# A change to a kernel

A Trainium2 kernel in raw Bass. Each change is traced through the code before it is run; then its result is given, and at the end why.

## The inputs

From the reference program:

~~~python
kernel_name = 'mk_adaln_d1_jaxref_r8_71baa8'
_drawn_inputs = setup_inputs
def setup_inputs(seed: int=0):
    np.random.seed(seed)
    _w = jnp.asarray
    def _L0_attn_setup():
        import jax, jax.numpy as jnp
        import numpy as np
        HIDDEN = 256
        KEY = 256
        EPS = 1e-05
        key = jax.random.key(seed)
        k1, k2, k3 = jax.random.split(key, 3)
        B, S = (4, 256)
        x = jax.random.normal(k1, (B, S, HIDDEN), dtype=jnp.float32)
        bq = 1.0 / np.sqrt(HIDDEN)
        qkv = jax.random.uniform(k2, (HIDDEN, KEY * 3), minval=-bq, maxval=bq, dtype=jnp.float32)
        bo = 1.0 / np.sqrt(KEY)
        o_proj = jax.random.uniform(k3, (KEY, HIDDEN), minval=-bo, maxval=bo, dtype=jnp.float32)
        gamma = jnp.ones((HIDDEN,), dtype=jnp.float32)
        beta = jnp.zeros((HIDDEN,), dtype=jnp.float32)
        return {'x': x, 'qkv': qkv, 'o_proj': o_proj, 'gamma': gamma, 'beta': beta}
    _L0_attn_in = _L0_attn_setup()
    def _L0_ffn_setup():
        import jax, jax.numpy as jnp
        import numpy as np
        TOP_K = 4
        key = jax.random.key(seed)
        ks = jax.random.split(key, 8)
        B, S, D, E, H, HS = (2, 256, 256, 16, 128, 512)
        scaled = lambda k, shape, fan: jax.random.normal(k, shape, jnp.float32) * fan ** (-0.5)
        return {'x': jax.random.normal(ks[0], (B, S, D), jnp.float32), 'w_router': scaled(ks[1], (D, E), D), 'we1': scaled(ks[2], (E, D, H), D), 'we3': scaled(ks[3], (E, D, H), D), 'we2': scaled(ks[4], (E, H, D), H), 'ws1': scaled(ks[5], (D, HS), D), 'ws3': scaled(ks[6], (D, HS), D), 'ws2': scaled(ks[7], (HS, D), HS)}
    _L0_ffn_in = _L0_ffn_setup()
    _L0_c = _w((lambda *s: np.random.randn(*s).astype(np.float32) * 0.05)(2, 256))
    _L0_wmod = _w((lambda *s: np.random.randn(*s).astype(np.float32) * 0.05)(256, 6 * 256) * 256 ** (-0.5))
    _d = {'L0_attn_x': _L0_attn_in['x'], 'L0_attn_qkv': _L0_attn_in['qkv'], 'L0_attn_o_proj': _L0_attn_in['o_proj'], 'L0_attn_gamma': _L0_attn_in['gamma'], 'L0_attn_beta': _L0_attn_in['beta'], 'L0_ffn_w_router': _L0_ffn_in['w_router'], 'L0_ffn_we1': _L0_ffn_in['we1'], 'L0_ffn_we3': _L0_ffn_in['we3'], 'L0_ffn_we2': _L0_ffn_in['we2'], 'L0_ffn_ws1': _L0_ffn_in['ws1'], 'L0_ffn_ws3': _L0_ffn_in['ws3'], 'L0_ffn_ws2': _L0_ffn_in['ws2'], 'L0_c': _L0_c, 'L0_wmod': _L0_wmod}
    _x0 = _d['L0_attn_x']
    _d['L0_attn_x'] = jax.random.normal(jax.random.fold_in(jax.random.key(seed), 1), (2, 1024, 256), dtype=_x0.dtype)
    del _x0
    return _d
def setup_inputs(seed=0):
    import zlib
    import numpy as np
    out = dict(_drawn_inputs(seed))
    spreads = {'L0_attn_gamma': (1.0, 0.6), 'L0_attn_beta': (0.0, 0.8)}
    factors = {'L0_attn_qkv': 5.127,
     'L0_attn_o_proj': 5.288,
     'L0_ffn_w_router': 3.585,
     'L0_ffn_we1': 3.366,
     'L0_ffn_we3': 3.273,
     'L0_ffn_we2': 3.227,
     'L0_ffn_ws1': 7.321,
     'L0_ffn_ws3': 6.899,
     'L0_ffn_ws2': 6.845}
    for name, (base, spread) in spreads.items():
        noise = np.random.default_rng([zlib.crc32(name.encode()), seed]).standard_normal(out[name].shape)
        drawn = base * np.exp(spread * noise) if base else spread * noise
        out[name] = jnp.asarray(drawn.astype(out[name].dtype))
    for name, factor in factors.items():
        out[name] = (out[name] * factor).astype(out[name].dtype)
    return out
~~~

## The kernel

This version passes the check below. Parts that the changes do not touch are left out, as marked.

~~~python
from contextlib import ExitStack
import concourse.bass as bass
from concourse import mybir
F32 = mybir.dt.float32
F32R = mybir.dt.float32r
ALU = mybir.AluOpType
ACT = mybir.ActivationFunctionType
AX = mybir.AxisListType
P = 128
D = 256
DC = D // P
B, S = 2, 1024
T = B * S
NT = S // P
TILES = B * NT
E = 16
TOPK = 4
H = 128
HS = 512
SH = HS // H
EX = SH + E
TB = 512
NB = T // TB
BT = TB // P
EPS = 1e-5
BANK = 512
MASKED = -1e30
GATE_FLOOR = 0.25
W1, W3, W2, WX = 0, D, 2 * D, 3 * D
UN = 4
NG = EX // UN
PEELED = 3
FIRST = -5
LAST = TILES
KEY_SLOTS = NT + 2
SPLIT_MM = 3
EARLY, MID = 11, 16
def slot_of(t):
    return t if t < KEY_SLOTS else t - KEY_SLOTS
def key_runs(first, end):
    runs = []
    for t in range(first, end):
        if runs and slot_of(t) == runs[-1][1] + runs[-1][2]:
            runs[-1][2] += 1
        else:
            runs.append([t - first, slot_of(t), 1])
    return runs
def units_of(t):
    row, i = divmod(t, NT)
    first = row * UNITS + (i if i < BT else BT + 2 * (i - BT))
    return [(first + n // BT, n, min(BT, i + 1 - n)) for n in range(0, i + 1, BT)]
UNITS = BT + 2 * (NT - BT)
PT_RING = 3
ROUTE = NT + 3
def tile_of_unit(u):
    row, v = divmod(u, UNITS)
    return row * NT + (v if v < BT else BT + (v - BT) // 2)
R_SHIFTED = NT + 1
R_ROW = R_SHIFTED + 15
def adaln_block(nc, x, qkv, o_proj, gamma, beta, w_router, we1, we3, we2, ws1, ws3, ws2, c_in, wmod, out):
    cw_dram = nc.dram_tensor("cw_rows", (EX, T), F32, kind="Internal").ap()
    ctx = ExitStack()
    with ctx:
        def sb(name, shape, dt=F32):
            return ctx.enter_context(nc.sbuf_tensor(name, shape, dt))
        def sem(name):
            return ctx.enter_context(nc.semaphore(name))
        w_raw = sb("w_raw", [P, EX, WX])
        h2T_hi = sb("h2T_hi", [P, DC, T], F32R)
        h2T_lo = sb("h2T_lo", [P, DC, T], F32R)
# ... lines 71 to 73 left out
        gate_b = sb("gate_b", [P, NB, D])
# ... lines 75 to 94 left out
        def r_part(at, n):
            return rpool[:, at:at + n]
        KS = KEY_SLOTS * P
        V_HI, Q_HI, V_LO, Q_LO = 0, KEY_SLOTS * D, KEY_SLOTS * D + 2 * D, 2 * KEY_SLOTS * D + 2 * D
# ... lines 99 to 110 left out
        def vq(v0, q0, t):
            at = v0 + slot_of(t) * D
            apart = q0 + t % 2 * D - at
            return r_part(at, 2 * apart).rearrange("p (two x) -> p two x", two=2)[:, :, 0:D]
# ... lines 115 to 117 left out
        G_HI, G_LO = V_HI + (NT - 2) * D, V_LO + (NT - 2) * D
# ... lines 119 to 121 left out
        def f_part(at, n):
            return fpool[:, at:at + n]
# ... lines 124 to 145 left out
        h2f = stage[:, 2048:2560].rearrange("p (s c t) -> p s c t", s=2, c=DC)
# ... lines 147 to 155 left out
        ps = ctx.enter_context(nc.psum_tensor("ps", [P, 8, BANK], F32))
        X0, Y0, Y1, TR = 4, 6, 7, 6
        def score_banks(t):
            return ps[:, 2 * (t % 2):2 * (t % 2) + 2, :].rearrange("p b n -> p (b n)")[:, 0:(t % NT + 1) * P]
        def pv_out(t):
            if t == TILES - 1:
                return ps[:, Y1, 0:D]
            if NT <= t < NT + 2:
                return ps[:, 2 * (t % 2), BANK - D:BANK]
            return ps[:, 2 * (t % 2) + 1, 0:D]
# ... lines 166 to 176 left out
        s_const, s_ones, s_siluc, s_silub, s_gt, s_wt_mm, s_wt_a, s_wt_d = (sem(n) for n in (
            "const", "ones", "siluc", "silub", "gate_chain", "wT_mm", "wT_act", "wT_dve"))
        s_mod1_mm, s_ga_mm, s_cols_mm, s_gb_mm = (sem(n) for n in ("mod1_mm", "gate_a_mm", "mod_cols_mm", "gate_b_mm"))
        s_mod1, s_ga_raw, s_ga, s_cols, s_gb_raw = (sem(n) for n in (
            "mod1", "gate_a_raw", "gate_a", "mod_cols", "gate_b_raw"))
        s_gb = sem("gate_b")
        s_wr0 = sem("router_pad_zeroed")
        s_table, s_eps = sem("act_table"), sem("eps")
# ... lines 185 to 188 left out
        tl = {n: sem("t_" + n) for n in (
            "bn1", "stat1", "u", "h", "bn2", "stat2", "xlo", "negmax", "vqlo", "ptlo", "rinv", "x1", "bn3", "stat3",
            "hlo",
            "eps1", "rstd1", "eps2", "rstd2", "shift2", "rmul", "resid", "eps3", "rstd3", "shift3", "z2",
            "xT", "vq", "scores", "pT", "h2T", "pv",
            "xn", "xf", "xhi", "exp", "vqhi", "pthi", "h2f", "hhi")}
        def done(eng, stage_, t):
            if t >= 0:
                eng.wait_ge(tl[stage_], t + 1)
# ... lines 198 to 206 left out
        def load_weights(eng, first, end, sem_):
            for c in range(DC):
                rows = slice(c * P, (c + 1) * P)
                for w, at in ((we1, W1), (we3, W3)):
                    eng.dma_start(w_raw[:, first:end, at + c * P:at + (c + 1) * P],
                                  w[first - SH:end - SH, rows, :].rearrange("e p h -> p e h")).then_inc(sem_, 16)
            eng.dma_start(w_raw[:, first:end, W2:WX],
                          we2[first - SH:end - SH].rearrange("e p d -> p e d")).then_inc(sem_, 16)
        block = ctx.enter_context(nc.Block())
        @block.sync
        def _(sp):
            with nc.allow_non_contiguous_dma(reason="small column loads"):
                sp.dma_start(cols[:, 2:2 + B, :], c_in.rearrange("b (c p) -> p b c", p=P)).then_inc(s_ld_c, 16)
            def token_tile(t):
                done(sp, "resid", t - 4)
                sp.dma_start(x_in[:, t % 4, :], x_t[t // NT, t % NT]).then_inc(s_x[t % 4], 16)
# ... lines 223 to 248 left out
            sp.wait_ge(s_cols_mm, 1)
            sp.wait_ge(s_gb_mm, 2)
            load_weights(sp, MID, EX, s_ld_w2)
            for t in range(10, TILES):
                token_tile(t)
            def weights(b, e, k, n):
                if not (isinstance(n, int) and n < 2):
                    sp.wait_ge(s_g, n - 2 + 1)
                row = cw_dram[e:e + 1, :] if isinstance(e, int) else cw_dram[bass.ds(e, 1), :]
                cut = row[:, b * TB:(b + 1) * TB] if isinstance(b, int) else row[:, bass.ds(b * TB, TB)]
                sp.dma_start(cwb[:, k % 2, :], cut.broadcast_to((P, TB))).then_inc(s_cwb[k % 2], 16)
            def store(b):
                sp.wait_ge(s_final, b + 1)
                dst = out_t[b] if isinstance(b, int) else out_t[bass.ds(b, 1)].rearrange("a p t d -> (a p) t d")
                sp.dma_start(dst, y_out).then_inc(s_out, 16)
            def group(b, g):
                for k in range(UN):
                    e = g * UN + k
                    weights(b, e, k, b * EX + e)
# ... lines 268 to 276 left out
            done(sp, "pT", B * UNITS - 1)
            done(sp, "hlo", TILES - 1)
            load_weights(sp, EARLY, MID, s_ld_w3)
            sp.wait_ge(s_cwst, 16)
# ... lines 281 to 302 left out
            sp.wait_ge(s_out, 16 * (NB + 1))
        @block.gpsimd
        def _(pool):
            nc.gpsimd.memset(eps[:], EPS).then_inc(s_eps, 1)
            nc.gpsimd.memset(ident[:], 1.0).then_inc(s_const, 1)
            nc.gpsimd.memset(mask_raw, 0.0).then_inc(s_const, 1)
            nc.gpsimd.memset(minus_half[:], -0.5).then_inc(s_const, 1)
            nc.gpsimd.memset(shared_row[:], 1.0 / (TOPK + 1)).then_inc(s_const, 1)
            nc.gpsimd.memset(wr_raw, 0.0).then_inc(s_wr0, 1)
            pool.wait_ge(s_const, 4)
            pool.wait_ge(s_eps, 1)
            nc.gpsimd.affine_select(out=ident[:], in_=ident[:], compare_op=ALU.is_equal, fill=0.0, base=0,
                                    pattern=[[-1, P]], channel_multiplier=1).then_inc(s_const, 1)
            nc.gpsimd.affine_select(out=mask_raw, in_=mask_raw, compare_op=ALU.is_ge, fill=MASKED,
                                    base=0, pattern=[[-1, P]], channel_multiplier=1).then_inc(s_const, 1)
            def inverse_std(n, t, read_by):
                v, r = veps[:, n - 1, t % 4:t % 4 + 1], rstd[:, n - 1, t % 4:t % 4 + 1]
                done(pool, f"stat{n}", t)
                nc.gpsimd.tensor_tensor(v, mv[:, n - 1, t % 4, 1:2], eps[:], ALU.add).then_inc(tl[f"eps{n}"], 1)
                done(pool, f"eps{n}", t)
                done(pool, read_by, t - 4)
                nc.gpsimd.tensor_tensor(r, v, minus_half[:], ALU.pow).then_inc(tl[f"rstd{n}"], 1)
            def mean_shift(n, t):
                done(pool, f"rstd{n}", t)
                nc.gpsimd.tensor_scalar(shift[:, n - 1, t % 4:t % 4 + 1], mv[:, n - 1, t % 4, 0:1],
                                        rstd[:, n - 1, t % 4:t % 4 + 1], -1.0, ALU.mult, ALU.mult
                                        ).then_inc(tl[f"shift{n}"], 1)
            def norm_of_h(t):
                inverse_std(2, t, "xn")
                mean_shift(2, t)
            def residual(t):
                done(pool, "h", t)
                if t % NT == 0:
                    pool.wait_ge(s_ga, t // NT + 1)
                nc.gpsimd.tensor_tensor(x1[:, t, :], h[:, t % 2, :], mod[:, t // NT, 2 * D:3 * D], ALU.mult
                                        ).then_inc(tl["rmul"], 1)
                done(pool, "rmul", t)
                nc.gpsimd.tensor_tensor(x1[:, t, :], x1[:, t, :], x_in[:, t % 4, :], ALU.add
                                        ).then_inc(tl["resid"], 1)
            def norm2(t):
                inverse_std(3, t, "z2")
                mean_shift(3, t)
                done(pool, "shift3", t)
                done(pool, "h2T", t - 2)
                nc.gpsimd.tensor_scalar(z2[:, t % 2, :], x1[:, t, :], rstd[:, 2, t % 4:t % 4 + 1],
                                        shift[:, 2, t % 4:t % 4 + 1], ALU.mult, ALU.add).then_inc(tl["z2"], 1)
            def split_lo(e, k, n):
                pool.wait_ge(s_whi, n + 1)
                src = w_raw[:, e, :] if isinstance(e, int) else w_raw[:, bass.ds(e, 1), :].rearrange("p a w -> p (a w)")
                pool.nop(nofuse=True)
                nc.gpsimd.tensor_tensor(w_lo[k], src, w_hi[k].bitcast(F32), ALU.subtract
                                        ).then_inc(s_wlo, 1)
            for s in range(FIRST, LAST + 1):
                if 0 <= s - 2:
                    norm2(s - 2)
                if s == LAST - 1:
                    split_lo(0, 0, 0)
                    split_lo(1, 1, 1)
                if s == LAST:
                    split_lo(2, 2, 2)
                    split_lo(3, 3, 3)
                if 0 <= s + 3 < TILES:
                    residual(s + 3)
                if s + 5 < TILES:
                    inverse_std(1, s + 5, "h")
                if 0 <= s + 4 < TILES:
                    norm_of_h(s + 4)
            def finish(b):
                pool.wait_ge(s_gated, b + 1)
                x1_b = (x1[:, b * BT:(b + 1) * BT, :] if isinstance(b, int)
                        else x1[:, bass.ds(b * BT, BT), :])
                pool.nop(nofuse=True)
                nc.gpsimd.tensor_tensor(y_out, y_out, x1_b, ALU.add).then_inc(s_final, 1)
            def group(b, g, static=False, last=False):
                for k in range(UN):
                    e = g * UN + k + 2
                    if static and e >= EX:
                        if not last:
                            split_lo(e - EX, (k + 2) % UN, b * EX + e)
                    else:
                        split_lo(e, (k + 2) % UN, b * EX + e)
            def rest(b, first=1, last=False):
                with pool.Fori(first, NG - 1) as g:
                    group(b, g)
                group(b, NG - 1, static=True, last=last)
            norm2(TILES - 1)
            for n in range(UN, UN + 2):
                split_lo(n, n % UN, n)
            group(0, 1, static=True)
            rest(0, first=2)
            group(1, 0, static=True)
            finish(0)
            with pool.Fori(1, NB - 1) as b:
                rest(b)
                group(b + 1, 0, static=True)
                finish(b)
            rest(NB - 1, last=True)
            pool.wait_ge(s_gated, NB)
            nc.gpsimd.tensor_tensor(y_out[:, 0:BT // 2, :], y_out[:, 0:BT // 2, :],
                                    x1[:, TILES - BT:TILES - BT // 2, :], ALU.add).then_inc(s_final_half[0], 1)
        @block.scalar
        def _(act):
            def load_modulation(n):
                act.dma_start(wmod_sb[:, :, 2 * n * D:2 * (n + 1) * D],
                              wmod[:, 2 * n * D:2 * (n + 1) * D].rearrange("(c p) n -> p c n", p=P)
                              ).then_inc(s_ld_wmod[n], 16)
            tables = [0]
            def load_table(func):
                act.wait_ge(s_eps, 1)
                if tables[0]:
                    act.wait_ge(s_table, tables[0])
                nc.scalar.activation(table_out[:], eps[:], func).then_inc(s_table, 1)
                tables[0] += 1
# ... lines 416 to 432 left out
            nc.scalar.activation(wqk_hi, ps[:, 6, :].rearrange("p (c d) -> p c d", c=DC), ACT.Copy,
                                 scale=D ** -0.5).then_inc(s_wqk_hi, 1)
            def wvo_copy():
                act.wait_ge(s_wvo_mm, 1)
                nc.scalar.activation(wT_sb[:, 2, :, :], ps[:, 7, :].rearrange("p (c d) -> p c d", c=DC), ACT.Copy
                                     ).then_inc(s_wvo_raw, 1)
            def wvo_split(b):
                act.wait_ge(s_wvf, b + 1)
                nc.scalar.activation(wvo_hi[:, b, :, :], wT_sb[:, b, :, :], ACT.Copy).then_inc(s_wvo_hi, 1)
            def gate_a_copy():
                act.wait_ge(s_ga_mm, 2)
                nc.scalar.activation(mod[:, 1, 2 * D:3 * D], ps[:, 3, 0:D], ACT.Copy).then_inc(s_ga_raw, 1)
            def gate_b_copy():
                act.wait_ge(s_gb_mm, 2)
                nc.scalar.activation(gate_b[:, 0:NB:2, :], ps[:, 3, :].rearrange("p (b d) -> p b d", b=B), ACT.Copy
                                     ).then_inc(s_gb_raw, 1)
            def router_weights():
                act.wait_ge(s_ld_wr, 16)
                nc.scalar.activation(wr_hi[:], wr_raw, ACT.Copy).then_inc(s_wr_hi, 1)
            def split_hi(e, k, n):
                if not (isinstance(n, int) and n < UN):
                    act.wait_ge(s_y, n - UN + 1)
                src = w_raw[:, e, :] if isinstance(e, int) else w_raw[:, bass.ds(e, 1), :].rearrange("p a w -> p (a w)")
                nc.scalar.activation(w_hi[k], src, ACT.Copy).then_inc(s_whi, 1)
            def silu_step(k, n):
                act.wait_ge(s_ab, n + 1)
                if not (isinstance(n, int) and n < 2):
                    act.wait_ge(s_glo, n - 2 + 1)
                else:
                    done(act, "resid", TILES - 1)
                nc.scalar.activation(act_g[:, k % 2, :], ps[:, 2 * (k % 2), :], ACT.Silu).then_inc(s_silu, 1)
            def vq_hi(t):
                done(act, "vq", t)
                done(act, "scores", t - 2)
                if t >= KEY_SLOTS:
                    done(act, "pv", NT - 1)
                nc.scalar.activation(vq(V_HI, Q_HI, t), ps[:, Y1, :].rearrange("p (two x) -> p two x", two=2),
                                     ACT.Copy).then_inc(tl["vqhi"], 1)
            setup_part = {-2: [wvo_copy], -1: [lambda: vq_hi(0)], 0: [gate_a_copy], 2: [gate_b_copy],
                          3: [lambda: wvo_split(1), router_weights]}
            def router_exp(row):
                act.wait_ge(s_rt, row * R_ROW + R_SHIFTED)
                nc.scalar.activation(cw, cw, ACT.Exp).then_inc(s_rexp, 1)
            def cw_evac(row):
                act.wait_ge(s_cwT_mm, row + 1)
                nc.scalar.activation(cwT, ps[0:E, TR:TR + 2, :].rearrange("p b n -> p (b n)"), ACT.Copy
                                     ).then_inc(s_cwT, 1)
            def norm2_hi(t):
                done(act, "h2T", t)
                done(act, "hlo", t - 2)
                if t == 0:
                    act.wait_ge(s_cols, 1)
                for c in range(DC):
                    last = nc.scalar.activation(h2f[:, t % 2, c, :], ps[:, Y0, c * P:(c + 1) * P], ACT.Identity,
                                                scale=mod_cols[:, t // NT, 1, c:c + 1],
                                                bias=mod_cols[:, t // NT, 0, c:c + 1])
                last.then_inc(tl["h2f"], 1)
                done(act, "h2f", t)
                nc.scalar.activation(h2T_hi[:, :, t * P:(t + 1) * P], h2f[:, t % 2, :, :], ACT.Copy
                                     ).then_inc(tl["hhi"], 1)
            for s in range(FIRST, LAST + 1):
                for part in setup_part.get(s, ()):
                    part()
                if s == LAST:
                    silu_step(0, 0)
                t = s - 1
# ... lines 499 to 532 left out
                if 0 < s + 1 < TILES:
                    vq_hi(s + 1)
                if s == -2:
                    wvo_split(0)
# ... lines 537 to 551 left out
                if s == ROUTE + 2:
                    router_exp(0)
                if s == LAST - 2:
                    act.wait_ge(s_ld_w, 10 * 16)
                    done(act, "vqlo", TILES - 1)
                    split_hi(0, 0, 0)
                    split_hi(1, 1, 1)
                if s == LAST - 1:
                    split_hi(2, 2, 2)
                    split_hi(3, 3, 3)
                    load_table(ACT.Silu)
            def g_hi_step(k, n):
                act.wait_ge(s_g, n + 1)
                if not (isinstance(n, int) and n < 2):
                    act.wait_ge(s_y, n - 2 + 1)
                nc.scalar.activation(g_hi[:, k % 2, :], act_g[:, k % 2, :], ACT.Copy).then_inc(s_ghi, 1)
            def evac(b):
                act.wait_ge(s_y, b * EX + EX)
                if not (isinstance(b, int) and b == 0):
                    act.wait_ge(s_yT_mm, b)
                nc.scalar.activation(yT[:, 0, :], ps[:, 4, :], ACT.Copy).then_inc(s_ya, 1)
            def group(b, g, static=False, evac_of=None, last=False):
                for k in range(UN):
                    n = b * EX + (g * UN + k)
                    silu_step(k, n)
                    e = g * UN + k + 2
                    if static and e >= EX:
                        if not last:
                            split_hi(e - EX, (k + 2) % UN, n + 2)
                    else:
                        split_hi(e, (k + 2) % UN, n + 2)
                    if k == 1 and evac_of is not None:
                        evac(evac_of)
                    g_hi_step(k, n)
            def rest(b, first=1, last=False):
                with act.Fori(first, NG - 1) as g:
                    group(b, g)
                group(b, NG - 1, static=True, last=last)
            def logits_row1():
                act.wait_ge(s_lgT_mm, 4)
                act.wait_ge(s_cwst, 16)
                nc.scalar.activation(logitsT, ps[0:E, TR:TR + 2, :].rearrange("p b n -> p (b n)"), ACT.Copy
                                     ).then_inc(s_lgT, 1)
            between = {(0, 2): lambda: norm2_hi(TILES - 1), (0, 3): logits_row1, (1, 2): lambda: router_exp(1),
                       (2, 1): lambda: cw_evac(1)}
            for g in range(PEELED):
                for k in range(UN):
# ... lines 599 to 618 left out
        def _(dve):
# ... lines 620 to 626 left out
            def k_weights():
                dve.wait_ge(s_wt_mm, 2)
                nc.vector.tensor_copy(wT_sb[:, 1, :, :], ps[:, 7, :].rearrange("p (k c) -> p k c", k=DC)
                                      ).then_inc(s_wt_d, 1)
            def modulation1(b):
                dve.wait_ge(s_mod1_mm, b + 1)
                nc.vector.tensor_copy(mod[:, b, 0:D], ps[:, b, 0:D]).then_inc(s_mod1, 1)
                nc.vector.tensor_scalar(mod[:, b, D:2 * D], ps[:, b, D:2 * D], 1.0, None, ALU.add
                                        ).then_inc(s_mod1, 1)
            gates = [0]
            def gate(dst, src, tmp):
                def then(ins):
                    gates[0] += 1
                    ins.then_inc(s_gt, 1)
# ... lines 641 to 648 left out
                return nc.vector.scalar_tensor_tensor(out=dst, in0=tmp, scalar=-1.0, in1=dst, op0=ALU.add, op1=ALU.mult)
            def gate_a(b):
                dst = mod[:, b, 2 * D:3 * D]
                if b == 0:
                    dve.wait_ge(s_ga_mm, 1)
                    gate(dst, ps[:, 2, 0:D], gate_tmp).then_inc(s_ga, 1)
                else:
                    dve.wait_ge(s_ga_raw, 1)
                    dve.wait_ge(s_ga, 1)
                    gate(dst, dst, gate_tmp).then_inc(s_ga, 1)
            def wqk_split():
                dve.wait_ge(s_wqk_hi, 1)
                nc.vector.scalar_tensor_tensor(out=wqk_lo, in0=ps[:, 6, :].rearrange("p (c d) -> p c d", c=DC),
                                               scalar=D ** -0.5, in1=wqk_hi.bitcast(F32), op0=ALU.mult,
                                               op1=ALU.subtract).then_inc(s_wqk_lo, 1)
            def wvo_gate(b):
                dve.wait_ge(s_wvo_raw, 1)
                dve.wait_ge(s_ga, b + 1)
                for c in range(DC):
                    last = nc.vector.tensor_tensor(wT_sb[:, b, c, :], wT_sb[:, 2, c, :], mod[:, b, 2 * D:3 * D],
                                                   ALU.mult)
                last.then_inc(s_wvf, 1)
            def wvo_split(b):
                dve.wait_ge(s_wvo_hi, b + 1)
                nc.vector.tensor_tensor(wvo_lo[:, b, :, :], wT_sb[:, b, :, :], wvo_hi[:, b, :, :].bitcast(F32),
                                        ALU.subtract).then_inc(s_wvo_lo, 1)
            def modulation2():
                dve.wait_ge(s_cols_mm, 1)
                for half in range(2):
                    for c in range(DC):
                        src = ps[:, 4, (half * DC + c) * B:(half * DC + c + 1) * B]
                        last = nc.vector.tensor_scalar(mod_cols[:, :, half, c], src, float(half), None, ALU.add)
                last.then_inc(s_cols, 1)
            def gate_b_chain():
                dve.wait_ge(s_gb_raw, 1)
                one, two = gate_b[:, 0:NB:2, :], gate_b[:, 1:NB:2, :]
                gate(one, one, two).then_inc(s_gb, 1)
                dve.wait_ge(s_gb, 1)
                nc.vector.tensor_copy(two, one).then_inc(s_gb, 1)
            def router_weights():
                dve.wait_ge(s_wr_hi, 1)
                nc.vector.tensor_tensor(wr_lo[:], wr_raw, wr_hi[:].bitcast(F32), ALU.subtract).then_inc(s_wr_lo, 1)
            setup_part = {-4: [lambda: modulation1(0), k_weights], -3: [wqk_split, lambda: gate_a(0), lambda: wvo_gate(0)],
                          0: [modulation2], 4: [lambda: wvo_split(1)], 5: [router_weights]}
            setup_late = {0: [lambda: modulation1(1)], 1: [lambda: gate_a(1)], 2: [lambda: wvo_gate(1)]}
            def stats(n, src, t):
                done(dve, f"stat{n}", t - 4)
                nc.vector.bn_stats(bn[:, n - 1, t % 4, :], src).then_inc(tl[f"bn{n}"], 1)
            def stats_end(n, t, *read_by):
                done(dve, f"bn{n}", t)
                for stage_ in read_by:
                    done(dve, stage_, t - 4)
                nc.vector.bn_aggr(mv[:, n - 1, t % 4, :], bn[:, n - 1, t % 4, :]).then_inc(tl[f"stat{n}"], 1)
            def x_lo(t):
                at = slot_of(t) * P
                done(dve, "xhi", t)
                nc.vector.tensor_tensor(xnT_lo[:, :, at:at + P], xf[:, t % 2, :, :],
                                        xnT_hi[:, :, at:at + P].bitcast(F32), ALU.subtract).then_inc(tl["xlo"], 1)
            def vq_lo(t):
                done(dve, "vqhi", t)
                nc.vector.tensor_tensor(vq(V_LO, Q_LO, t), ps[:, Y1, :].rearrange("p (two x) -> p two x", two=2),
                                        vq(V_HI, Q_HI, t).bitcast(F32), ALU.subtract).then_inc(tl["vqlo"], 1)
            def norm2_lo(t):
                done(dve, "hhi", t)
                nc.vector.tensor_tensor(h2T_lo[:, :, t * P:(t + 1) * P], h2f[:, t % 2, :, :],
                                        h2T_hi[:, :, t * P:(t + 1) * P].bitcast(F32), ALU.subtract
                                        ).then_inc(tl["hlo"], 1)
            chain = [0]
            def link(ins):
                chain[0] += 1
                ins.then_inc(s_rt, 1)
            def settle():
                dve.wait_ge(s_rt, chain[0])
            full = (P, NT, E)
            def route_top(row):
                lg = logits[:, row * NT:(row + 1) * NT, :]
                dve.wait_ge(s_lg_mm, row + 1)
                nc.vector.tensor_copy(lg, ps[:, Y0, 0:NT * E].rearrange("p (t e) -> p t e", e=E)).then_inc(s_lg, 1)
                dve.wait_ge(s_lg, row + 1)
                for t in range(NT):
                    link(nc.vector.max(top8[:, t, :], lg[:, t, :]))
                settle()
                dve.wait_ge(s_cwT_mm, row)
                link(nc.vector.tensor_tensor(cw, lg, top8[:, :, 0:1].broadcast_to(full), ALU.subtract))
                assert chain[0] == row * R_ROW + R_SHIFTED
            def route_select(row):
# ... lines 735 to 766 left out
            def step(k, n, slot_round, between=None):
# ... lines 768 to 776 left out
                dve.wait_ge(s_ghi, n + 1)
                if not (isinstance(n, int) and n < 2):
                    dve.wait_ge(s_y, n - 2 + 1)
                nc.vector.tensor_tensor(g_lo[:, k % 2, :], act_g[:, k % 2, :], g_hi[:, k % 2, :].bitcast(F32),
                                        ALU.subtract).then_inc(s_glo, 1)
            for s in range(FIRST, LAST + 1):
                for part in setup_part.get(s, ()):
                    part()
                t = s - 1
                if 0 <= t < TILES:
                    for u, first, n in units_of(t):
                        done(dve, "pthi", u)
                        nc.vector.tensor_tensor(pT_lo[:, u % PT_RING, 0:n * P], ps[:, X0 + u % 2, 0:n * P],
                                                pT_hi[:, u % PT_RING, 0:n * P].bitcast(F32), ALU.subtract
                                                ).then_inc(tl["ptlo"], 1)
                a, c = s + 5, s + 4
# ... lines 793 to 798 left out
                if 0 <= c < TILES:
# ... lines 800 to 804 left out
                    nc.vector.scalar_tensor_tensor(out=h[:, c % 2, :], in0=x_in[:, c % 4, :],
                                                   scalar=mv[:, 0, c % 4, 0:1], in1=mod[:, c // NT, D:2 * D],
                                                   op0=ALU.subtract, op1=ALU.mult).then_inc(tl["u"], 1)
                t = s
                if 0 <= t < TILES:
# ... lines 810 to 813 left out
                if a < TILES:
                    stats_end(1, a, "u", "eps1")
                if 0 <= s + 2 < TILES and s > -1:
                    x_lo(s + 2)
                if 0 <= c < TILES:
# ... lines 819 to 825 left out
                    wvo_split(0)
                t = s - 1
                if 0 <= t < TILES:
                    done(dve, "exp", t)
                    done(dve, "x1", t - 4)
                    nc.vector.reciprocal(rinv[:, t % 4:t % 4 + 1], rowsum[:, t % 4:t % 4 + 1]
                                         ).then_inc(tl["rinv"], 1)
                if 0 <= s + 1 < TILES and s != -1:
                    vq_lo(s + 1)
                if 0 <= c < TILES:
                    done(dve, "h", c)
                    stats(2, h[:, c % 2, :], c)
                if s == LAST:
                    step(0, 0, 1, lambda: norm2_lo(TILES - 2))
                t = s - 1
                if 0 <= t < TILES:
                    done(dve, "rinv", t)
                    done(dve, "resid", t)
                    done(dve, "pv", t)
                    nc.vector.scalar_tensor_tensor(out=x1[:, t, :], in0=pv_out(t),
                                                   scalar=rinv[:, t % 4:t % 4 + 1], in1=x1[:, t, :],
                                                   op0=ALU.mult, op1=ALU.add).then_inc(tl["x1"], 1)
                if 0 <= c < TILES:
                    stats_end(2, c, "shift2")
                if 0 <= t < TILES:
                    done(dve, "x1", t)
                    stats(3, x1[:, t, :], t)
                if 0 <= s - 2 < TILES and s < LAST:
                    norm2_lo(s - 2)
                if 0 <= t < TILES:
                    stats_end(3, t, "shift3")
                for part in setup_late.get(s, ()):
                    part()
                if s == ROUTE + 1:
                    route_top(0)
                if s == ROUTE + 2:
                    route_select(0)
                if s == ROUTE + 3:
                    route_weights(0)
            def evac(b):
                dve.wait_ge(s_y, b * EX + EX)
                if not (isinstance(b, int) and b == 0):
                    dve.wait_ge(s_yT_mm, b)
                nc.vector.tensor_copy(yT[:, 1, :], ps[:, 5, :]).then_inc(s_yd, 1)
            def gated(b):
                dve.wait_ge(s_yT_mm, b + 1)
                if not (isinstance(b, int) and b == 0):
                    dve.wait_ge(s_out, b * 16)
                g_b = gate_b[:, b:b + 1, :] if isinstance(b, int) else gate_b[:, bass.ds(b, 1), :]
                nc.vector.tensor_tensor(y_out, ps[:, TR:TR + 2, :].rearrange("p k (t d) -> p (k t) d", d=D),
                                        g_b.broadcast_to((P, BT, D)), ALU.mult).then_inc(s_gated, 1)
            def group(b, g, evac_of=None):
                for k in range(UN):
                    between = (lambda: evac(evac_of)) if k == 1 and evac_of is not None else None
                    step(k, b * EX + (g * UN + k), b * (EX // 2) + (g * 2 + (k // 2 + 1)), between)
            def rest(b, first=1):
                with dve.Fori(first, NG) as g:
                    group(b, g)
            between = {(0, 2): lambda: norm2_lo(TILES - 1)}
            after = {(2, 1): gate_b_chain, (1, 0): lambda: route_top(1), (1, 1): lambda: route_select(1),
                     (1, 2): lambda: route_weights(1)}
            for g in range(PEELED):
                for k in range(UN):
# ... lines 889 to 891 left out
                        after[g, k]()
            rest(0, first=PEELED)
            dve.wait_ge(s_cwst, 32)
            group(1, 0, evac_of=0)
            gated(0)
            with dve.Fori(1, NB - 1) as b:
                rest(b)
                group(b + 1, 0, evac_of=b)
                gated(b)
            rest(NB - 1)
            evac(NB - 1)
            dve.wait_ge(s_out, (NB - 1) * 16)
            for half in range(2):
                rows = slice(half * BT // 2, (half + 1) * BT // 2)
                dve.wait_ge(s_yT_mm, NB + half)
                nc.vector.tensor_tensor(y_out[:, rows, :], ps[:, TR + half, :].rearrange("p (t d) -> p t d", d=D),
                                        gate_b[:, NB - 1:NB, :].broadcast_to((P, BT // 2, D)), ALU.mult
                                        ).then_inc(s_gated, 1)
            dve.wait_ge(s_gated, NB + 1)
            nc.vector.tensor_tensor(y_out[:, rows, :], y_out[:, rows, :], x1[:, TILES - BT // 2:TILES, :], ALU.add
                                    ).then_inc(s_final_half[1], 1)
        @block.tensor
        def _(pe):
            def split3(dst, w, x_, first, last):
                nc.tensor.matmul(dst, w[0], x_[0], start=first, stop=False)
                nc.tensor.matmul(dst, w[0], x_[1], start=False, stop=False)
                return nc.tensor.matmul(dst, w[1], x_[0], start=False, stop=last)
            WARM_UP = 10
            def modulation(dst, n0, n1, b):
                for c in range(DC):
                    last = nc.tensor.matmul(dst, silu_b[:, b, c, :], wmod_sb[:, c, n0:n1], start=(c == 0),
                                            stop=(c == DC - 1))
                return last
            pe.wait_ge(s_const, 6)
            for _ in range(WARM_UP):
                nc.tensor.transpose(ps[:, 3, 0:P], ident[:], ident[:])
            pe.wait_ge(s_silub, 2)
            pe.wait_ge(s_ld_wmod[0], 16)
            modulation(ps[:, 0, :], 0, 2 * D, 0).then_inc(s_mod1_mm, 1)
            pe.wait_ge(s_ld_qkv, 16)
            for m, bank in ((0, 6), (1, 7), (2, 5)):
                for k in range(DC):
                    for c in range(DC):
                        last = nc.tensor.transpose(ps[:, bank, k * D + c * P:k * D + (c + 1) * P],
                                                   qkv_sb[:, c, m * D + k * P:m * D + (k + 1) * P], ident[:])
                last.then_inc(s_wt_mm, 1)
            pe.wait_ge(s_wt_a, 1)
            pe.wait_ge(s_wt_d, 1)
            for c in range(DC):
                for k in range(DC):
                    last = nc.tensor.matmul(ps[:, 6, c * D:(c + 1) * D], wT_sb[:, 0, k, c * P:(c + 1) * P],
                                            wT_sb[:, 1, k, :], start=(k == 0), stop=(k == DC - 1))
            last.then_inc(s_wqk_mm, 1)
            pe.wait_ge(s_ld_wmod[1], 16)
            modulation(ps[:, 2, 0:D], 2 * D, 3 * D, 0).then_inc(s_ga_mm, 1)
            pe.wait_ge(s_wt_a, 2)
            pe.wait_ge(s_ld_o, 16)
            for c in range(DC):
                for k in range(DC):
                    last = nc.tensor.matmul(ps[:, 7, c * D:(c + 1) * D], wT_sb[:, 2, k, c * P:(c + 1) * P],
                                            o_sb[:, k, :], start=(k == 0), stop=(k == DC - 1))
            last.then_inc(s_wvo_mm, 1)
            def modulation1():
                pe.wait_ge(s_silub, 4)
                modulation(ps[:, 1, :], 0, 2 * D, 1).then_inc(s_mod1_mm, 1)
            def gate_a():
                modulation(ps[:, 3, 0:D], 2 * D, 3 * D, 1).then_inc(s_ga_mm, 1)
            def modulation2():
                pe.wait_ge(s_ld_wmod[2], 16)
                for half in range(2):
                    for m in range(DC):
                        n0 = (3 + half) * D + m * P
                        for c in range(DC):
                            last = nc.tensor.matmul(ps[:, 4, (half * DC + m) * B:(half * DC + m + 1) * B],
                                                    wmod_sb[:, c, n0:n0 + P], silu_c[:, :, c],
                                                    start=(c == 0), stop=(c == DC - 1))
                last.then_inc(s_cols_mm, 1)
            def gate_b():
                pe.wait_ge(s_ga_raw, 1)
                for b in range(B):
                    modulation(ps[:, 3, b * D:(b + 1) * D], 5 * D, 6 * D, b).then_inc(s_gb_mm, 1)
            def project(t):
                done(pe, "xlo", t)
                done(pe, "vqlo", t - 1)
                if t % NT == 0:
                    pe.wait_ge(s_wvo_lo, t // NT + 1)
                tok = slice(slot_of(t) * P, (slot_of(t) + 1) * P)
                for c in range(DC):
                    split3(ps[:, Y1, 0:D], (xnT_hi[:, c, tok], xnT_lo[:, c, tok]),
                           (wvo_hi[:, t // NT, c, :], wvo_lo[:, t // NT, c, :]), c == 0, c == DC - 1)
                for m in range(DC):
                    for c in range(DC):
                        last = split3(ps[:, Y1, D + m * P:D + (m + 1) * P],
                                      (wqk_hi[:, c, m * P:(m + 1) * P], wqk_lo[:, c, m * P:(m + 1) * P]),
                                      (xnT_hi[:, c, tok], xnT_lo[:, c, tok]), c == 0, c == DC - 1)
                last.then_inc(tl["vq"], 1)
            setup_part = {-1: [modulation1, gate_a, lambda: project(0)], 0: [modulation2], 1: [gate_b]}
            def transpose_back(t):
                done(pe, "z2", t)
                done(pe, "xf", min(t + 4, TILES - 1))
                done(pe, "h2f", t - 1)
                for c in range(DC):
                    last = nc.tensor.transpose(ps[:, Y0, c * P:(c + 1) * P], z2[:, t % 2, c * P:(c + 1) * P],
                                               ident[:])
                last.then_inc(tl["h2T"], 1)
            def logits_half(row, half, bank):
                pe.wait_ge(s_wr_lo, 1)
                done(pe, "hlo", row * NT + (half + 1) * BT - 1)
                tok = slice(row * S + half * TB, row * S + (half + 1) * TB)
                for c in range(DC):
                    last = split3(ps[:, bank, :], (wr_hi[:, c, :], wr_lo[:, c, :]),
                                  (h2T_hi[:, c, tok], h2T_lo[:, c, tok]), c == 0, c == DC - 1)
                last.then_inc(s_lgT_mm, 1)
            def logits_back(row):
                pe.wait_ge(s_lgT, 2 + row)
                for t in range(NT):
                    last = nc.tensor.transpose(ps[:, Y0, t * E:(t + 1) * E], logitsT[:, t * P:(t + 1) * P],
                                               ident[0:E, 0:E])
                last.then_inc(s_lg_mm, 1)
            def cw_rows(row):
                if row == 0:
                    done(pe, "h2f", TILES - 4)
                    done(pe, "vqlo", TILES - 1)
                pe.wait_ge(s_rt, (row + 1) * R_ROW)
                for t in range(NT):
                    last = nc.tensor.transpose(ps[0:E, TR + t // BT, (t % BT) * P:(t % BT + 1) * P], cw[:, t, :],
                                               ident[:])
                last.then_inc(s_cwT_mm, 1)
            def gate_up(b, k, n):
                pe.wait_ge(s_wlo, n + 1)
                if not (isinstance(n, int) and n < 2):
                    pe.wait_ge(s_up, n - 2 + 1)
                elif n == 1:
                    done(pe, "exp", TILES - 1)
                tok = slice(b * TB, (b + 1) * TB) if isinstance(b, int) else bass.ds(b * TB, TB)
                for bank, at_ in ((2 * (k % 2), W1), (2 * (k % 2) + 1, W3)):
                    if at_ == W3 and isinstance(n, int) and n == 0:
                        done(pe, "x1", TILES - 2)
                    for c in range(DC):
                        cols_ = slice(at_ + c * P, at_ + (c + 1) * P)
                        last = split3(ps[:, bank, :], (w_hi[k][:, cols_], w_lo[k][:, cols_]),
                                      (h2T_hi[:, c, tok], h2T_lo[:, c, tok]), c == 0, c == DC - 1)
                last.then_inc(s_ab, 1)
            for s in range(FIRST, LAST + 1):
                for part in setup_part.get(s, ()):
                    part()
                t = s - 1
# ... lines 1039 to 1053 left out
                if 0 <= t < TILES:
# ... lines 1055 to 1064 left out
                    for first in range(0, i + 1, BT):
# ... lines 1066 to 1070 left out
                        for off, slot, n in key_runs(row0 + first, row0 + end):
                            masked = own and first + off + n == end
                            keys = slice(slot * P, (slot + n) * P)
                            for c in range(DC):
                                last = split3(dst[:, off * P:(off + n) * P], (qT_hi[:, t % 2, c, :], qT_lo[:, t % 2, c, :]),
                                              (xnT_hi[:, c, keys], xnT_lo[:, c, keys]), c == 0,
                                              c == DC - 1 and not masked)
                        if own:
                            last = nc.tensor.matmul(dst[:, (i - first) * P:(i - first + 1) * P], ident_r[:], mask_r[:],
# ... lines 1080 to 1082 left out
                if 0 <= t < TILES:
                    done(pe, "xn", t)
                    done(pe, "xf", t - 1)
                    done(pe, "h2f", t - 5)
                    if t == 0:
                        pe.wait_ge(s_wqk_lo, 1)
# ... lines 1089 to 1094 left out
                if 0 < s + 1 < TILES:
                    project(s + 1)
                if s == LAST - 1:
                    cw_rows(0)
                if 0 <= s - 2 < TILES and s < LAST - 1:
                    transpose_back(s - 2)
                if s == LAST:
                    gate_up(0, 1, 1)
                    transpose_back(s - 2)
                t = s - 1
                if 0 <= t < TILES:
# ... lines 1106 to 1121 left out
                    last.then_inc(tl["pv"], 1)
                if s == LAST - 1:
                    pe.wait_ge(s_cwT, 1)
                    transpose_back(s - 2)
                    done(pe, "exp", TILES - 2)
                    gate_up(0, 0, 0)
                if s == ROUTE + 1:
                    done(pe, "h2f", s - 2)
                    logits_back(0)
            def down(k, n, first=False, final=False, drained=None):
                pe.wait_ge(s_glo, n + 1)
                if drained is not None:
                    pe.wait_ge(s_ya, drained)
                    pe.wait_ge(s_yd, drained)
                for c in range(DC):
                    cols_ = slice(W2 + c * P, W2 + (c + 1) * P)
                    last = split3(ps[:, 4 + c, :], (w_hi[k][:, cols_], w_lo[k][:, cols_]),
                                  (g_hi[:, k % 2, :], g_lo[:, k % 2, :]), first, final)
                last.then_inc(s_y, 1)
            def turn_back(b):
                pe.wait_ge(s_ya, b + 1)
                pe.wait_ge(s_yd, b + 1)
                if not (isinstance(b, int) and b == 0):
                    pe.wait_ge(s_gated, b)
                for j in range(BT):
                    for c in range(DC):
                        last = nc.tensor.transpose(
                            ps[:, TR + j // 2, (j % 2) * D + c * P:(j % 2) * D + (c + 1) * P],
                            yT[:, c, j * P:(j + 1) * P], ident[:])
                    if (isinstance(b, int) and b == NB - 1 and j == 1) or j == BT - 1:
                        last.then_inc(s_yT_mm, 1)
            def head(b, before):
                for k in range(UN):
                    n = b * EX + k
                    gate_up(b, k, n)
                    if k >= 2:
                        down(k - 2, n - 2, first=(k == 2), drained=before + 1)
                    else:
                        down(k + 2, n - 2, final=(k == 1))
                turn_back(before)
            def rest(b, first=1):
                with pe.Fori(first, NG) as g:
                    for k in range(UN):
                        n = b * EX + (g * UN + k)
                        gate_up(b, k, n)
                        down((k + 2) % UN, n - 2)
            def logits_row1():
                pe.wait_ge(s_cwT, 1)
                done(pe, "h2f", TILES - 1)
                for half in range(2):
                    logits_half(1, half, TR + half)
# ... lines 1173 to 1192 left out
_INS = ['L0_attn_x', 'L0_attn_qkv', 'L0_attn_o_proj', 'L0_attn_gamma', 'L0_attn_beta', 'L0_ffn_w_router',
        'L0_ffn_we1', 'L0_ffn_we3', 'L0_ffn_we2', 'L0_ffn_ws1', 'L0_ffn_ws3', 'L0_ffn_ws2', 'L0_c', 'L0_wmod']
_OUTS = [((B, S, D), 'float32')]
def kernel(**inputs):
# ... lines 1197 to 1202 left out
    for name in _INS:
        a = _np.ascontiguousarray(inputs[name])
        arrays[f"in_{name}_dram"] = a
        args.append(nc.dram_tensor(f"in_{name}_dram", a.shape, _mybir.dt.from_np(a.dtype), kind="ExternalInput").ap())
    for i, (shape, dtype) in enumerate(_OUTS):
        dt = _mybir.dt.from_np(_np.dtype(dtype))
        args.append(nc.dram_tensor(f"out_{i}_dram", shape, dt, kind="ExternalOutput").ap())
# ... lines 1210 to 1213 left out
~~~

## The check

Each version is built for the chip and then run in the instruction-level simulator with its race detector on. The run must end, and the outputs must be finite and agree with the reference within bounds. A version can fail by a data race, a semaphore race, a deadlock, NaN or inf, wrong values, a read of memory that it has not written, or a refusal by the build. The simulator fills memory that was never written with NaN and refuses most reads of bytes that still belong to an earlier tile.

## Change 1, to the kernel above

~~~diff
--- before.py
+++ after.py
@@ -352,6 +352,11 @@
                 pool.nop(nofuse=True)
                 nc.gpsimd.tensor_tensor(w_lo[k], src, w_hi[k].bitcast(F32), ALU.subtract
                                         ).then_inc(s_wlo, 1)
+            def norm2_lo(t):
+                done(pool, "hhi", t)
+                nc.gpsimd.tensor_tensor(h2T_lo[:, :, t * P:(t + 1) * P], h2f[:, t % 2, :, :],
+                                        h2T_hi[:, :, t * P:(t + 1) * P].bitcast(F32), ALU.subtract
+                                        ).then_inc(tl["hlo"], 1)
             for s in range(FIRST, LAST + 1):
                 if 0 <= s - 2:
                     norm2(s - 2)
@@ -365,6 +370,8 @@
                     residual(s + 3)
                 if s + 5 < TILES:
                     inverse_std(1, s + 5, "h")
+                if 0 <= s - 3 < LAST - 4:
+                    norm2_lo(s - 3)
                 if 0 <= s + 4 < TILES:
                     norm_of_h(s + 4)
             def finish(b):
@@ -468,7 +475,7 @@
                     done(act, "pv", NT - 1)
                 nc.scalar.activation(vq(V_HI, Q_HI, t), ps[:, Y1, :].rearrange("p (two x) -> p two x", two=2),
                                      ACT.Copy).then_inc(tl["vqhi"], 1)
-            setup_part = {-2: [wvo_copy], -1: [lambda: vq_hi(0)], 0: [gate_a_copy], 2: [gate_b_copy],
+            setup_part = {-2: [wvo_copy], -1: [gate_a_copy, lambda: vq_hi(0)], 2: [gate_b_copy],
                           3: [lambda: wvo_split(1), router_weights]}
             def router_exp(row):
                 act.wait_ge(s_rt, row * R_ROW + R_SHIFTED)
@@ -850,7 +857,7 @@
                 if 0 <= t < TILES:
                     done(dve, "x1", t)
                     stats(3, x1[:, t, :], t)
-                if 0 <= s - 2 < TILES and s < LAST:
+                if 0 <= s - 2 < TILES and LAST - 2 <= s < LAST:
                     norm2_lo(s - 2)
                 if 0 <= t < TILES:
                     stats_end(3, t, "shift3")
@@ -916,7 +923,7 @@
                 nc.tensor.matmul(dst, w[0], x_[0], start=first, stop=False)
                 nc.tensor.matmul(dst, w[0], x_[1], start=False, stop=False)
                 return nc.tensor.matmul(dst, w[1], x_[0], start=False, stop=last)
-            WARM_UP = 10
+            WARM_UP = 14
             def modulation(dst, n0, n1, b):
                 for c in range(DC):
                     last = nc.tensor.matmul(dst, silu_b[:, b, c, :], wmod_sb[:, c, n0:n1], start=(c == 0),
@@ -966,10 +973,9 @@
                                                     wmod_sb[:, c, n0:n0 + P], silu_c[:, :, c],
                                                     start=(c == 0), stop=(c == DC - 1))
                 last.then_inc(s_cols_mm, 1)
-            def gate_b():
+            def gate_b(b):
                 pe.wait_ge(s_ga_raw, 1)
-                for b in range(B):
-                    modulation(ps[:, 3, b * D:(b + 1) * D], 5 * D, 6 * D, b).then_inc(s_gb_mm, 1)
+                modulation(ps[:, 3, b * D:(b + 1) * D], 5 * D, 6 * D, b).then_inc(s_gb_mm, 1)
             def project(t):
                 done(pe, "xlo", t)
                 done(pe, "vqlo", t - 1)
@@ -985,7 +991,7 @@
                                       (wqk_hi[:, c, m * P:(m + 1) * P], wqk_lo[:, c, m * P:(m + 1) * P]),
                                       (xnT_hi[:, c, tok], xnT_lo[:, c, tok]), c == 0, c == DC - 1)
                 last.then_inc(tl["vq"], 1)
-            setup_part = {-1: [modulation1, gate_a, lambda: project(0)], 0: [modulation2], 1: [gate_b]}
+            setup_part = {-1: [modulation1, gate_a, lambda: project(0)], 0: [modulation2, lambda: gate_b(0)], 1: [lambda: gate_b(1)]}
             def transpose_back(t):
                 done(pe, "z2", t)
                 done(pe, "xf", min(t + 4, TILES - 1))
~~~

### Trace

1. Hunks in diff order.
 - Pool gains `norm2_lo(t)`: it reads `h2f[:, t % 2]` and `h2T_hi`, writes `h2T_lo`, waits `hhi`, increments `hlo`.
 - The Pool loop calls `norm2_lo(s - 3)` when `0 <= s - 3 < LAST - 4`.
 - ACT: `gate_a_copy` moves from stage 0 to stage -1, ahead of `vq_hi(0)`. It touches bank 3, `mod[:, 1, 2D:3D]` and `s_ga_raw`.
 - DVE: the loop's `norm2_lo(s - 2)` is restricted to `LAST - 2 <= s < LAST`.
 - PE: `WARM_UP` goes from 10 to 14 (bank 3).
 - PE: `gate_b` takes `b`; b=0 runs at stage 0 and b=1 at stage 1 (bank 3, `s_gb_mm`).

2. Coverage of tiles. LAST = 16, so Pool runs t = 0 (s=3) to t = 11 (s=14). DVE runs t = 12 (s=14) and t = 13 (s=15), then 14 by `step(0, 0, 1, lambda: norm2_lo(TILES - 2))` and 15 by `between[(0, 2)]`. Each of the 16 tiles is split exactly once. `hlo` ends at 16, so SP's `done(sp, "hlo", TILES - 1)` is met.

3. Operands on Pool. `h2f` is a view of `stage`, and `h2T_hi` and `h2T_lo` come from `sb(...)`. None is PSUM, which the Trainium skill's PSUM page forbids to GpSimd. The form matches `split_lo`, a Pool subtract of two tensors with one bitcast from F32R. Producers: `h2f` and `h2T_hi` of tile t come from `norm2_hi(t)`, whose last increment is `hhi`, and Pool waits for it with `done(pool, "hhi", t)`. ACT's queue is strict FIFO, and the `hhi` instruction itself waits for `h2f`. Read after write is closed.

4. Can Pool deadlock? First trip, s=3: `norm2(1)`, `residual(6)`, `inverse_std(1, 8, "h")`, then `norm2_lo(0)`, waiting `hhi >= 1`. That needs `z2(0)`, which Pool issued at s=2, then `transpose_back(0)` at PE stage 2. Middle trip, s=9: `norm2_lo(6)` needs `z2(6)`, issued at Pool s=8. Last trip, s=14: `norm2_lo(11)` needs `z2(11)`, issued at s=13. Always an earlier Pool stage, and `transpose_back(t)` asks for `xf(t + 4)`, whose Pool inputs from `norm_of_h(t + 4)` were issued at s = t. In return, `norm2_hi(t)` waits `hlo` for t-2, which Pool issues at s = t+1, before `z2(t)` at s = t+2. The printed lines show no cycle. PE's `logits_half(0, ...)` also waits for `hlo` 4 and 8, but its calls sit in left-out lines, so its stage cannot be checked.

5. Write after read on `h2f`. `norm2_hi(t)` overwrites slot t%2 after `done(act, "hlo", t - 2)`. For t up to 12, the value asked is at most 11. DVE's first increment comes only after `hhi >= 13`, hence after `norm2_hi(12)` saw `hlo >= 11`. So those values can come only from Pool tiles 0 to 10. Closed up to t = 12.

6. The handover: are Pool's increment for tile 11 and DVE's for tile 12 ordered? Both add to `tl["hlo"]`.
 - DVE's `norm2_lo(12)` waits `hhi >= 13`, thus `norm2_hi(12)`, thus `h2T(12)` and `hlo >= 11`.
 - `h2T(12)` needs `z2(12)`, from Pool's `norm2(12)` at s=14.
 - In Pool's stage 14, `norm2(s - 2)` = `norm2(12)` comes first and `norm2_lo(11)` follows it. So `z2(12)` says nothing about tile 11's split, and `hlo >= 11` covers only tiles 0 to 10.
 - In the other direction, `norm2_lo(11)` waits only `hhi >= 12`, so nothing puts it after or before DVE's split.
 The two increments are concurrent. After Pool's eleven increments, value 12 can be reached by either engine.

7. Who waits on value 12? `norm2_hi(13)` executes `done(act, "hlo", 11)`, which is `hlo >= 12`. It means that Pool has finished reading `h2f` slot 1 for tile 11. With Pool 0..10 plus DVE 12, the count is also 12. So different increments can meet this wait.

8. Does that become lost data? `norm2_hi(13)` first waits `h2T(13)`, hence `z2(13)`, which Pool issues at s=15 after `norm2_lo(11)`. The cores of GpSimd are not barriered, but each core serves its own partitions in sequence, and the completion of `z2(13)` needs all eight. Tile 11's read is therefore over when ACT writes slot 1. The wrong meeting of the semaphore is masked for values by this other path, so wrong values or an overwrite of `h2f` are not the expected symptom. The semaphore itself remains with two unordered incrementers around an awaited value.

9. Later values. `norm2_hi(14)` asks 13, which needs both concurrent increments. DVE's tile 13 waits `hhi >= 14`, after `norm2_hi(13)`, hence after Pool's tile 11. From 13 on, the set of increments is fixed. The ambiguity is the single value 12. `logits_half(1, 0, ...)` also asks 12, but after `done(pe, "h2f", TILES - 1)`, when `hlo` is already at least 14.

10. `gate_a_copy` at stage -1. It waits `s_ga_mm >= 2`; PE issues `modulation1`, `gate_a`, then `project(0)` in stage -1, so `gate_a` does not sit behind `vq_hi(0)`. Its target is read by DVE's `gate_a(1)` after `dve.wait_ge(s_ga_raw, 1)`, and by Pool for row 1 after `s_ga`. Closed.

11. `gate_b(0)` at PE stage 0. It overwrites bank 3 columns 0:256 after `pe.wait_ge(s_ga_raw, 1)`, so ACT's copy is done. `wmod_sb` columns 5D:6D come under `s_ld_wmod[2]`, awaited in `modulation2` just before. `gate_b(1)` starts a group in the same bank and clears the bits, not the data, by the Trainium skill's PSUM page; b=0 is already complete and accumulates no more. `gate_b_copy` waits `s_gb_mm >= 2`, both from PE. Tile 1's scores fill only 256 columns of bank 2, and `pv_out(1)` in bank 3 comes at stage 2. Closed.

12. `WARM_UP` adds four transposes to bank 3, ahead of everything else there on PE. The gate's first matmul starts a fresh group. Closed.

13. Weighing. Coverage, operands, bank 3 and the printed waits hold. One fault stands: Pool's `norm2_lo(11)` and DVE's `norm2_lo(12)` increment `hlo` with no order, and `hlo >= 12` can be met by either. It is structural, independent of timing, though its data effect is masked by `z2(13)`. The forecast is a semaphore race; the doubt is whether the detector credits the masking path.

Verdict before the run: it fails with a semaphore race (chance of passing: 37 in 100).

### Result

The version passed the check.

## Why change 1 passed

A near version failed with a data race:

~~~text
RaceCondition: Single-core race (core 0)
READ(w_raw) without proper synchronization with prior op WRITE(w_raw) that updates ld_wmod2 to 16, but this READ only waited on ld_wmod2 >= 0. The prior op is SDMA packets on HWDGE queue of Activation (qActDynamicHW) engines 0,1,2,3,4,5,6,7,8,9,10,11,12,13,14,15 (#3 on engine 0).
Prior Instruction I-1177 : ACT DMACopy out=[dt.float32@w_raw_set+13056:[[15360, 128], [1536, 2], [1, 512]]] in=[dt.float32@in_L0_wmod_dram_set+1024:[[1536, 128], [196608, 2], [1, 512]]] queue=qActDynamicHW mode=Copy oob_is_err=True cce_op=AluOpType.bypass single_packet=False ant_dge_precooked=True  update:S[ld_wmod2]+=16
[cut]
~~~

From that version to this one:

~~~diff
--- before.py
+++ after.py
@@ -353,4 +353,9 @@
                 nc.gpsimd.tensor_tensor(w_lo[k], src, w_hi[k].bitcast(F32), ALU.subtract
                                         ).then_inc(s_wlo, 1)
+            def norm2_lo(t):
+                done(pool, "hhi", t)
+                nc.gpsimd.tensor_tensor(h2T_lo[:, :, t * P:(t + 1) * P], h2f[:, t % 2, :, :],
+                                        h2T_hi[:, :, t * P:(t + 1) * P].bitcast(F32), ALU.subtract
+                                        ).then_inc(tl["hlo"], 1)
             for s in range(FIRST, LAST + 1):
                 if 0 <= s - 2:
@@ -366,4 +371,6 @@
                 if s + 5 < TILES:
                     inverse_std(1, s + 5, "h")
+                if 0 <= s - 3 < LAST - 4:
+                    norm2_lo(s - 3)
                 if 0 <= s + 4 < TILES:
                     norm_of_h(s + 4)
@@ -851,5 +858,5 @@
                     done(dve, "x1", t)
                     stats(3, x1[:, t, :], t)
-                if 0 <= s - 2 < TILES and s < LAST:
+                if 0 <= s - 2 < TILES and LAST - 2 <= s < LAST:
                     norm2_lo(s - 2)
                 if 0 <= t < TILES:
@@ -985,5 +992,5 @@
                                       (xnT_hi[:, c, tok], xnT_lo[:, c, tok]), c == 0, c == DC - 1)
                 last.then_inc(tl["vq"], 1)
-            setup_part = {-1: [modulation1, gate_a, lambda: project(0)], 0: [lambda: gate_b(0), lambda: gate_b(1), modulation2]}
+            setup_part = {-1: [modulation1, gate_a, lambda: project(0)], 0: [modulation2, lambda: gate_b(0)], 1: [lambda: gate_b(1)]}
             def transpose_back(t):
                 done(pe, "z2", t)
~~~

The easiest break was `gate_b` reading modulation weights that have not arrived. `load_modulation(2)` fills `wmod` columns 4D:6D, and `gate_b(b)` multiplies by columns 5D:6D, yet its only wait is `pe.wait_ge(s_ga_raw, 1)`. What protects it is list order: `0: [modulation2, lambda: gate_b(0)], 1: [lambda: gate_b(1)]`. PE therefore executes `pe.wait_ge(s_ld_wmod[2], 16)` before either gate matmul.

The near version had `[lambda: gate_b(0), lambda: gate_b(1), modulation2]`. Its message reports a read that "only waited on ld_wmod2 >= 0" against the ACT DMA at source offset 1024, which is 4D. The reader is cut off; likely it is `gate_b(0)`'s matmul.

The split of `hlo` also holds. `norm2_hi(13)` waits for `h2T` of tile 13, thus for `z2(13)`, which Pool issues after `norm2_lo(11)`. All twelve Pool increments precede its `done(act, "hlo", t - 2)`, so DVE's increment for tile 12 cannot stand in for a missing one. The deciding rule for the load is the Trainium skill's: only the full 16 means a DMA's data has landed.

On a chip. No chip run of this version is shown, and a pass in the simulator leaves that open.

The trace in hindsight. Step 7 went wrong: "So different increments can meet this wait." Two unordered increments were taken for a semaphore race without asking whether one could still be missing when the wait runs. Step 8 printed the answer and used it only for the data: `norm2_hi(t)` begins with `done(act, "h2T", t)`, and for t = 13 that path passes through `z2(13)`, issued in Pool's stage 15 behind `norm2_lo(11)`. At that point `hlo` already holds Pool's 12, and DVE can only add to it. Step 13 then called the masking a doubt about the detector, although the order holds on every schedule. Step 8's "wrong meeting of the semaphore", step 9's "The ambiguity is the single value 12" and step 13's "One fault stands" repeat step 7's error: when the wait for 12 runs, no Pool increment is missing. That this is why the checker stayed silent is likely; no run isolates it.

Step 11 did close the near version's fault, naming `s_ld_wmod[2]` "awaited in `modulation2` just before". Step 13 counts it only under "the printed waits hold".

To carry over. When a change splits one semaphore's increments between two engines, ask for each awaited value whether all intended increments are already ordered before the wait by another path, or whether each increment that the wait does not count is ordered after the wait or after the increments that it counts. When setup calls that read a DMA's data are reordered, check that the call holding the load's wait still comes first.
